# A change to a kernel

A Trainium2 kernel in raw Bass. Each change is traced through the code before it is run; then its result is given, and at the end why.

## The inputs

From the reference program:

~~~python
kernel_name = 'mk_seq_postln_d2_jaxref_r8_8f329f'
~~~

The reference program's inputs, by name, type and shape:

~~~text
L0_attn_x: float32 [2, 1024, 256]
L0_attn_w_qkv: float32 [256, 768]
L0_attn_w_out: float32 [256, 256]
L0_attn_ln_scale: float32 [16]
L0_attn_ln_bias: float32 [16]
L0_ffn_gate_w: float32 [2, 256]
L0_ffn_w_gate: float32 [2, 1024, 256]
L0_ffn_w_up: float32 [2, 1024, 256]
L0_ffn_w_down: float32 [2, 256, 1024]
L1_attn_Wq: float32 [256, 256]
L1_attn_bq: float32 [256]
L1_attn_Wk: float32 [256, 256]
L1_attn_bk: float32 [256]
L1_attn_Wv: float32 [256, 256]
L1_attn_bv: float32 [256]
L1_attn_Wo: float32 [256, 256]
L1_attn_bo: float32 [256]
L1_ffn_gate_w: float32 [256, 32]
L1_ffn_wg: float32 [32, 256, 96]
L1_ffn_wu: float32 [32, 256, 96]
L1_ffn_wd: float32 [32, 96, 256]
L1_ffn_sg: float32 [256, 192]
L1_ffn_su: float32 [256, 192]
L1_ffn_sd: float32 [192, 256]
~~~

## The kernel

This version passes the check below. Parts that the changes do not touch are left out, as marked.

~~~python
from contextlib import ExitStack
from itertools import count, zip_longest
import numpy as np
import concourse.bass as bass
from concourse import mybir
F32 = mybir.dt.float32
F32R = mybir.dt.float32r
BF16 = mybir.dt.bfloat16
ALU = mybir.AluOpType
ACT = mybir.ActivationFunctionType
X_AXIS = mybir.AxisListType.X
XY_AXES = mybir.AxisListType.XY
P = 128
BATCH, SEQ, CH = 2, 1024, 256
TILES = SEQ // P
HALF = TILES // 2
ALL_TILES = BATCH * TILES
KB = CH // P
BANK = 512
QCH = 512
EPS = 1e-5
WEIGHTS_AHEAD = 2
# ... lines 23 to 26 left out
class Signal:
    def __init__(self, sem, engine, step=1):
        self.sem, self.engine, self.step, self.at, self.sent = sem, engine, step, {}, 0
# ... lines 30 to 33 left out
    def by(self, *name):
        self.sent += self.step
        assert self.at[name] == self.sent, name
        return self.sem
class Queue:
    def __init__(self, eng):
        self.eng, self.reached = eng, {}
    def wait_ge(self, signal, *name):
        value = signal.at[name]
        if self.reached.get(signal.sem, 0) < value:
            self.eng.wait_ge(signal.sem, value)
# ... lines 45 to 54 stand in the diff
class Attention:
    def __init__(self, layer, heads, softmax, buf):
        self.layer, self.heads, self.softmax = layer, heads, softmax
        self.d = d = CH // heads
        self.rows = 32 if softmax else 64
        self.group = P // self.rows
        self.groups = heads // self.group
        self.quads = heads // 4
# ... lines 63 to 73 left out
        self.xt_hi = self.xt[:, 0:KB * SEQ].rearrange("p (k n) -> p k n", k=KB)
        self.xt_lo = self.xt[:, KB * SEQ:].rearrange("p (k n) -> p k n", k=KB)
        self.q_rows = buf("q_rows", [P, 2, TILES * P], F32R)
# ... lines 77 to 92 stand in the diff
        return slice(h % self.group * self.rows, (h % self.group + 1) * self.rows)
    def pieces(self, rows, slot):
        return rows[:, slot, :].rearrange("p (t h f) -> p t h f", t=TILES, h=self.group)
class Experts:
    def __init__(self, layer, groups, n_experts, buf):
        self.layer, self.groups, self.n = layer, groups, n_experts
        T = BATCH * SEQ
        E = n_experts
        self.xt_hi = buf("fxt_hi", [P, KB, T], F32R)
        self.xt_lo = buf("fxt_lo", [P, KB, T], F32R)
        self.parts = {n: (buf(f"{n}_hi", [P, 2, 1024], F32R), buf(f"{n}_lo", [P, 2, 1024], F32R))
                      for n in ("gate", "up", "down")}
# ... lines 105 to 129 left out
    def weights(self, name, n, j, k, slot):
        f0, width, tiles, kind = self.groups[n]
        at = k * width * tiles + j * width
        return tuple(p[:, slot, at:at + width] for p in self.parts[name])
OUT = 6 * BANK
ROUTER_BANKS = (2 * BANK, 5 * BANK)
MAX_PLANS = {
# ... lines 137 to 140 left out
    5: (((5, 2, 6, 0),), 8),
    6: (((6, 3, 7, 0),), 8),
    7: (((7, 4, 8, 0),), 8),
# ... lines 144 to 150 stand in the diff
def first_query(c, key):
    return max(key - 4 * c, 0) * P
def cut_places(A, g, t0, t1, which, half, slot):
    rows, slot = (A.q_rows, slot) if which == 0 else (A.k_rows, 0)
# ... lines 155 to 159 left out
def products(pe, dst, lhs, rhs, last=True):
# ... lines 161 to 163 left out
    for i, (a, c) in enumerate(terms):
        inst = pe.matmul(dst, a, c, start=i == 0, stop=last and i == len(terms) - 1)
# ... lines 166 to 168 left out
def build_program(nc, ins, out):
    ctx = ExitStack()
    with ctx:
        def sb(name, shape, dt=F32, stack=ctx):
            return stack.enter_context(nc.sbuf_tensor(name, shape, dt))
        def signal(name, engine, step=1):
            return Signal(ctx.enter_context(nc.semaphore(name)), engine, step)
        psum = ctx.enter_context(nc.psum_tensor("psum", [P, 8 * BANK], F32))
        def pair_of_banks(slot, n=1024):
            return psum[:, slot * 1024:slot * 1024 + n]
# ... lines 179 to 215 left out
        scored = signal("scored", "PE")
# ... lines 217 to 226 left out
        dve_set = signal("dve_set", "DVE")
        dve_cut = signal("dve_cut", "DVE")
        rotating = signal("rotating", "DVE")
        max_known = signal("max_known", "DVE")
# ... lines 231 to 241 left out
        def walk(work_of):
            latest = {}
            def do(unit, **what):
                if unit in work_of:
                    work_of[unit](**what)
            def mark(sig, *name):
                latest[sig.engine] = sig.event(*name)
                return latest[sig.engine]
            def fence():
# ... lines 251 to 256 stand in the diff
            def plan_to_channels(name, tiles, hi, lo, ready, free):
                slot, slot_free = pairs.take()
                mark(turned, *name)
# ... lines 260 to 262 left out
                do("to_channels", name=name, tiles=tiles, hi=hi, lo=lo, ready=ready, free=free, slot=slot,
                   slot_free=slot_free)
# ... lines 265 to 281 left out
            def plan_attention(A, start):
                L, poly = A.layer, not A.softmax
# ... lines 284 to 299 left out
                if L == 0:
                    for name in ("bias0", "bias1", "pick"):
                        loading(name)
                    for i in range(7):
# ... lines 304 to 313 stand in the diff
                        part()
                def x_to_channels(b, c, free):
                    cols = slice(c * 512, (c + 1) * 512)
                    return plan_to_channels(("x", L, b, c), [x[:, b * TILES + 4 * c + i, :] for i in range(4)],
                                            A.xt_hi[:, :, cols], A.xt_lo[:, :, cols], x_ready[2 * b + c], free)
                for b in range(BATCH):
                    before = before_next if b else start
                    xt_done = [first_chunk if b else x_to_channels(b, 0, before), x_to_channels(b, 1, before)]
                    qk_done, u_free = [()] * TILES, {}
                    def project(t):
                        slot, slot_free = pairs.take()
# ... lines 325 to 363 left out
                    def cut_parts(g, t0=0, t1=TILES, hurry=False):
# ... lines 365 to 369 left out
                        def step(which, half):
                            waits = (*qk_done[t0:t1], *rows_clear, *free,
# ... lines 372 to 384 left out
                            do("cut", A=A, g=g, t0=t0, t1=t1, hurry=hurry, which=which, half=half, slot=slot, name=name,
                               waits=waits)
# ... lines 387 to 390 left out
                    def turn(g, t0=0, t1=TILES):
                        slot, _, done = group[g]
                        if t0 == 0:
                            q_slot, q_free = qt_ring[0].take()
                            qt_at[g] = (q_slot, q_free, [])
                        q_slot, q_free, q_ready = qt_at[g]
                        if t0 == 0:
                            kt_at[g] = (*kt_ring.take(), [])
                        k_slot, k_free, k_ready = kt_at[g]
                        halves = range(t0 // 4, t1 // 4)
                        q_pair, q_pair_free = pairs.take()
                        mark(turned, "q", L, b, g, t0)
                        q_out = mark(act_copied, "qt", L, b, g, t0)
                        pairs.give(q_pair, q_out)
                        q_ready.append(q_out)
                        k_pair, k_pair_free = pairs.take()
                        k_gone = mark(turned, "k", L, b, g, t0)
                        if poly and t1 == TILES:
                            q_ring.give(slot, k_gone)
                        k_out = mark(act_copied, "kt", L, b, g, t0)
                        pairs.give(k_pair, k_out)
                        k_ready.append(k_out)
                        do("turn", A=A, b=b, g=g, t0=t0, t1=t1, slot=slot, done=done, q_slot=q_slot, q_free=q_free,
                           q_pair=q_pair, q_pair_free=q_pair_free, k_pair=k_pair, k_pair_free=k_pair_free,
                           k_slot=k_slot, k_free=k_free, before=before)
                        for half in halves:
# ... lines 417 to 437 stand in the diff
                        mark(pool_cut, "max", b, g, half, 0)
                        max_done["cut", g] = mark(pool_cut, "max", b, g, half)
                        do("cut_max", A=A, b=b, g=g, half=half, slot=group[g][0], known=max_done[g])
                    def turn_max(g, half):
                        slot = group[g][0]
                        pair, pair_free = pairs.take()
                        gone = mark(turned, "max", b, g, half)
                        if half:
                            q_ring.give(slot, gone)
                        else:
                            qt_at["max", g] = (*qt_ring[1].take(), [])
                        q_slot, q_free, q_ready = qt_at["max", g]
                        q_out = mark(act_copied, "max", b, g, half)
                        pairs.give(pair, q_out)
                        q_ready.append(q_out)
                        do("turn_max", A=A, b=b, g=g, half=half, slot=slot, pair=pair, pair_free=pair_free, q_slot=q_slot,
                           q_free=q_free, before=before)
# ... lines 455 to 461 stand in the diff
                        if closes:
                            if c == 0:
                                o_turn[quad] = (*oc_ring.take(), [])
# ... lines 465 to 474 stand in the diff
                        for h0 in (0, 2):
                            slot, slot_free = pairs.take()
                            if A.softmax:
                                q_slot, _, q_ready = qt_at["max", quad]
                                q_slot, q_ready, g = 2 + q_slot, (q_ready[c],), quad
                            else:
                                g = 2 * quad + h0 // 2
                                q_slot, _, q_ready = qt_at[g]
                            k_slot, _, k_ready = kt_at[g]
# ... lines 484 to 486 left out
                            on_pool = c == 1 and step == 3 and h0 == 0
                            if poly:
                                done = mark(pool_raised if on_pool else raised, L, b, quad, c, step, h0)
                            ready.append(done)
# ... lines 491 to 500 stand in the diff
                                masked = mark(pool_raised, L, b, quad, c, step, "masked", key)
# ... lines 502 to 508 stand in the diff
                            weigh()
                        oc, _, o_ready = o_turn[quad]
                        pair, pair_free = pairs.take()
# ... lines 512 to 521 left out
                    def turn_out(c, ready):
                        cols = slice(c * 512, (c + 1) * 512)
# ... lines 524 to 526 left out
                    def project_out(c):
                        slot, slot_free = pairs.take()
# ... lines 529 to 562 left out
                    else:
                        for g in (0, 1):
                            cut(g, HALF, TILES, hurry=True)
                            turn(g, HALF, TILES)
                    for quad in range(A.quads):
# ... lines 568 to 594 stand in the diff
                                for n in range(4):
                                    between.append((at + 0.8 * n, lambda g=g, n=n, parts=parts: (
                                        parts.extend(cut_parts(g) if n == 0 else []), parts[n]())))
                                between.append((at + 3.75, lambda g=g: turn(g)))
                        if quad == A.quads - 1:
                            half_done = []
                            between.append((5.5, lambda q=quad: half_done.append(normalize(q, 0, HALF))))
                            between.append((7, lambda: turn_out(0, half_done[0])))
# ... lines 603 to 609 stand in the diff
                                next(half_steps, None)
                        for _, what in between:
                            what()
                    while due:
# ... lines 614 to 624 left out
            def plan_experts(F, start):
# ... lines 626 to 631 left out
                def weight_parts(n):
# ... lines 633 to 638 left out
                    def cut(i, name, low):
# ... lines 640 to 644 left out
                        do("cut_weights", F=F, n=n, i=i, name=name, low=low, slot=box["slot"],
                           waits=(box["in"], *box["free"], *start))
# ... lines 647 to 650 left out
                xt_done = []
                for c in range(4):
                    cols = slice(c * 512, (c + 1) * 512)
# ... lines 654 to 660 stand in the diff
                comb_done, coef_ready, picks_ready = [], [], []
                if E != 2:
                    mark(dve_set, "score", L)
                    mark(dve_set, "comb", L)
# ... lines 665 to 668 left out
                def logits_parts():
# ... lines 670 to 678 left out
                    do("turn_logits", F=F, waits=(*read[0], *read[1]), start=start)
# ... lines 680 to 689 left out
                def routing_many():
# ... lines 691 to 714 left out
                    for c in range(4):
                        mark(turned, "comb", L, c)
                        done = mark(act_copied, L, "comb", c)
                        do("turn_comb", F=F, c=c, waits=(comb_done[c - 2],) if c > 1 else free)
# ... lines 719 to 804 left out
        def _(sync):
# ... lines 806 to 845 left out
            def bring_weights(F, n, free):
                f0, width, tiles, _ = F.groups[n]
                cols = width * tiles
# ... lines 849 to 864 left out
            walk(dict(begin=begin, attention_setup=attention_setup, bias_setup=bias_setup, router_setup=router_setup,
                     picks_setup=picks_setup, bring_weights=bring_weights, store=store))
            q.wait_ge(stored, ALL_TILES // 4 - 1)
# ... lines 868 to 873 stand in the diff
                return inst
            def to_channels(name, tiles, ready, slot, slot_free, **_):
                q.wait_ge(*ident_in)
                for e in (*ready, *slot_free):
# ... lines 878 to 880 left out
            def project(A, b, t, slot, slot_free, xt_done, w_ready, **_):
                cols = slice(t * P, (t + 1) * P)
                base = slot * 1024
# ... lines 884 to 887 left out
                for k in range(KB):
                    for a, w in ((A.xt_hi, A.w_hi), (A.xt_hi, A.w_lo), (A.xt_lo, A.w_hi)):
# ... lines 890 to 892 left out
                        inst = pe.matmul(psum[:, base + 512:base + 768], a[:, k, cols], w[:, k, 512:768],
                                         start=opens, stop=closes)
                if A.softmax:
                    q.wait_ge(pool_set, "bias", 6)
                    pe.matmul(psum[:, base:base + 512], ones[:], bias_rows[:, 0:512], start=False, stop=True)
                    inst = pe.matmul(psum[:, base + 512:base + 768], ones[:], bias_rows[:, 512:768],
                                     start=False, stop=True)
                inst.then_inc(projected.by(A.layer, b, t), 1)
            def turn(A, b, g, t0, t1, slot, done, q_pair, q_pair_free, k_pair, k_pair_free, **_):
                tiles = range(t0, t1)
                for e in (*done[0], *q_pair_free):
                    q.wait_ge(*e)
                transposes(pair_of_banks(q_pair), [A.q_rows[:, slot, t * P:(t + 1) * P].bitcast(F32) for t in tiles]
                           ).then_inc(turned.by("q", A.layer, b, g, t0), 1)
                for e in (*done[1], *k_pair_free):
# ... lines 908 to 929 stand in the diff
                inst.then_inc(max_scored.by(b, g, plan, h0), 1)
            def turn_max(A, b, g, half, slot, pair, pair_free, **_):
                q.wait_ge(pool_cut, "max", b, g, half)
                for e in pair_free:
                    q.wait_ge(*e)
# ... lines 935 to 941 stand in the diff
                masked = A.softmax and keys[0][0] >= 4 * c
                for n, (key, at) in enumerate(keys):
                    q0 = first_query(c, key)
                    early = max(0, q0 + 2 * P - QCH) if not masked else 0
                    for h in (h0, h0 + 1):
                        base = slot * 1024 + (h - h0) * 512 + at
                        rows = A.head_rows(h)
# ... lines 949 to 954 stand in the diff
                        bank = psum[:, slot * 1024 + (h - h0) * 512:slot * 1024 + (h - h0 + 1) * 512]
# ... lines 956 to 964 stand in the diff
                for n, (key, at) in enumerate(steps[step][0]):
                    q0 = first_query(c, key)
                    for h in range(4):
                        col = (4 * quad + h) * (A.d + 1)
                        inst = pe.matmul(psum[32 * h:32 * h + 32, bank + q0:bank + QCH], A.v[:, key, col:col + 32],
                                         A.probs[:, slot, h, at:at + QCH - q0], start=step == 0,
                                         stop=step == len(steps) - 1)
                inst.then_inc(weighed.by(A.layer, b, quad, c, step), 1)
# ... lines 973 to 977 left out
            def project_out(A, b, c, slot, slot_free, turned_out, wo_ready, **_):
                base = slot * 1024
# ... lines 980 to 990 left out
                inst.then_inc(projected.by(A.layer, b, "out", c), 1)
# ... lines 992 to 1001 left out
            def turn_logits(F, waits, **_):
                E = F.n
                for e in waits:
# ... lines 1005 to 1008 left out
                inst.then_inc(turned.by(F.layer, "logits"), 1)
            def turn_comb(F, c, waits):
                bank = (2 + 3 * (c % 2)) * BANK
                q.wait_ge(routed, F.layer, "share", 4)
                for e in waits:
# ... lines 1014 to 1035 left out
            def down(F, n, c, j, slot, w_slot, w_ready, first, last, out_free, **_):
# ... lines 1037 to 1041 left out
                for a, w in ((F.hid_hi, w_hi), (F.hid_hi, w_lo), (F.hid_lo, w_hi)):
                    q.wait_ge(*((act_cut if a is F.hid_hi else pool_cut), F.layer, n, c, j))
# ... lines 1044 to 1047 left out
                inst.then_inc(downed.by(F.layer, n, c, j), 1)
# ... lines 1049 to 1052 left out
        def _(act):
# ... lines 1054 to 1063 left out
            def to_channels(name, hi, free, slot, **_):
# ... lines 1065 to 1067 left out
                copy(hi, pair_of_banks(slot).rearrange("p (k n) -> p k n", k=KB)).then_inc(act_cut.by(*name), 1)
# ... lines 1069 to 1086 left out
            def cut(A, g, t0, t1, hurry, which, half, slot, name, waits):
# ... lines 1088 to 1090 left out
                for e in waits:
# ... lines 1092 to 1096 left out
            def turn(A, b, g, t0, t1, q_slot, q_free, q_pair, k_pair, k_slot, k_free, before, **_):
                cols, n = slice(t0 * P, t1 * P), (t1 - t0) * P
                q.wait_ge(turned, "q", A.layer, b, g, t0)
                for e in (*q_free, *before):
                    q.wait_ge(*e)
                copy(A.qt[:, q_slot, cols], pair_of_banks(q_pair, n)).then_inc(act_copied.by("qt", A.layer, b, g, t0), 1)
                q.wait_ge(turned, "k", A.layer, b, g, t0)
                for e in k_free:
                    q.wait_ge(*e)
                copy(A.kt[:, k_slot, cols], pair_of_banks(k_pair, n)).then_inc(act_copied.by("kt", A.layer, b, g, t0), 1)
            def turn_max(A, b, g, half, pair, q_slot, q_free, before, **_):
                q.wait_ge(turned, "max", b, g, half)
                for e in (*q_free, *before):
                    q.wait_ge(*e)
                copy(A.qt[:, 2 + q_slot, half * 512:(half + 1) * 512], pair_of_banks(pair, 512)
                     ).then_inc(act_copied.by("max", b, g, half), 1)
            def scores(A, b, quad, c, step, h0, p_slot, p_free, slot, qk_done, **_):
                view, dst = scored_view(A, c, step, h0, p_slot, slot)
                q.wait_ge(scored, A.layer, b, quad, c, step, h0)
                for e in (*p_free, *qk_done):
                    q.wait_ge(*e)
                act.activation(dst, view, ACT.Exp if A.softmax else ACT.Square
                               ).then_inc(exped.by(A.layer, b, quad, c, step, h0), 1)
            def weigh(A, b, quad, c, step, closes, oc, oc_free, **_):
                if not closes:
                    return
# ... lines 1123 to 1129 stand in the diff
                t0, t1 = 4 * g, 4 * g + 4
                q.wait_ge(normed, *names[2])
                act.activation(ln_sd[:, t0:t1], ln_sd[:, t0:t1], ACT.Sqrt).then_inc(rooted.by(*names[2]), 1)
# ... lines 1133 to 1140 left out
            def logits(F, c, start, **_):
                base = ROUTER_BANKS[c % 2]
# ... lines 1143 to 1147 left out
            def route_two(F):
                q.wait_ge(routed, F.layer, "before exp", 1)
# ... lines 1150 to 1173 left out
        def _(dve):
            q = Queue(dve)
            def begin():
# ... lines 1177 to 1179 left out
                dve.tensor_copy(later_bf[:], later[:]).then_inc(dve_set.by("masks"), 1)
            def attention_setup(A, start, **_):
# ... lines 1182 to 1186 left out
                if A.softmax:
                    q.wait_ge(pool_set, "k", L)
                    dve.memset(A.pieces(A.k_rows, 0)[:, :, :, 3 * A.d:3 * A.d + 2].bitcast(F32), 1.0
                               ).then_inc(dve_set.by("k", L), 1)
# ... lines 1191 to 1261 left out
            def cut(A, g, t0, t1, hurry, which, half, slot, name, waits):
# ... lines 1263 to 1268 left out
                                      ).then_inc(dve_cut.by(*name, 1), 1)
                elif A.softmax and which == 0:
                    for e in waits:
# ... lines 1272 to 1306 stand in the diff
                q.wait_ge(exped, A.layer, b, quad, c, step, h0)
                dve.tensor_tensor(dst, dst, dst, ALU.mult).then_inc(raised.by(A.layer, b, quad, c, step, h0), 1)
            def normalize(A, b, quad, t0, t1, pair, before, **_):
# ... lines 1310 to 1320 left out
            def project_out(A, b, c, slot, x_before, **_):
# ... lines 1322 to 1326 left out
                dve.tensor_tensor(xs, pair_of_banks(slot), xs, ALU.add).then_inc(added.by(A.layer, g), 1)
            def norm_moments(g, names, ready):
# ... lines 1329 to 1333 left out
                inst.then_inc(normed.by(*names[0]), 1)
# ... lines 1335 to 1337 left out
                inst.then_inc(normed.by(*names[1]), 1)
# ... lines 1339 to 1341 left out
            def norm_scale(g, names):
# ... lines 1343 to 1349 left out
                inst.then_inc(normed.by(*names[4]), 1)
            def picks_setup(F, start):
                for e in start:
                    q.wait_ge(*e)
                dve.memset(F.score[:], -1.0).then_inc(dve_set.by("score", F.layer), 1)
                dve.memset(F.comb_rows[:].bitcast(F32), 0.0).then_inc(dve_set.by("comb", F.layer), 1)
            def turn_logits(F, start, **_):
                E = F.n
# ... lines 1358 to 1362 left out
            def route_two(F):
                L, E = F.layer, F.n
                wide = [P, ALL_TILES, E]
                q.wait_ge(routed, L, "logits")
                dve.tensor_tensor(F.top[:], F.logits[:, :, 0], F.logits[:, :, 1], ALU.max
                                  ).then_inc(routed.by(L, "before exp", 0), 1)
                q.wait_ge(routed, L, "before exp", 0)
                dve.tensor_tensor(F.prob[:], F.logits[:], F.top[:].unsqueeze(2).to_broadcast(wide), ALU.subtract
                                  ).then_inc(routed.by(L, "before exp", 1), 1)
# ... lines 1372 to 1387 left out
            def route_score(F):
# ... lines 1389 to 1392 left out
                q.wait_ge(dve_set, "score", L)
                dve.reciprocal(F.score[:, :, 0:F.n], F.logits[:]).then_inc(routed.by(L, "score"), 1)
            def route_best(F, half):
# ... lines 1396 to 1398 left out
                inst.then_inc(routed.by(F.layer, "best", half), 1)
            def route_rest(F, half):
# ... lines 1401 to 1407 left out
                inst.then_inc(routed.by(L, "rest", half), 1)
            def route_pick(F):
                L, E = F.layer, F.n
# ... lines 1411 to 1416 left out
                dve.tensor_reduce(F.tot[:], F.comb[:], X_AXIS, ALU.add).then_inc(routed.by(L, "pick", 2), 1)
            def route_share(F):
                L, E = F.layer, F.n
# ... lines 1420 to 1428 left out
                q.wait_ge(dve_set, "comb", L)
# ... lines 1430 to 1473 left out
        def _(pool):
# ... lines 1475 to 1491 left out
            def bias_setup():
                def step(i, inst):
                    inst.then_inc(pool_set.by("bias", i), 1)
# ... lines 1495 to 1524 left out
            def cut(A, g, t0, t1, hurry, which, half, slot, name, waits):
# ... lines 1526 to 1528 left out
                for e in waits:
# ... lines 1530 to 1543 left out
            def cut_max(A, b, g, half, slot, known):
                t0, t1 = half * 4, half * 4 + 4
                nm = A.neg_max[:, g % 2, 0, t0:t1, :].unsqueeze(3)
                at = A.pieces(A.q_rows, slot)[:, t0:t1, :, 3 * A.d:3 * A.d + 1]
                at_lo = A.pieces(A.q_rows, slot)[:, t0:t1, :, 3 * A.d + 1:3 * A.d + 2]
                q.wait_ge(*known)
                copy(at, nm).then_inc(pool_cut.by("max", b, g, half, 0), 1)
                q.wait_ge(pool_cut, "max", b, g, half, 0)
                pool.tensor_tensor(at_lo, nm, at.bitcast(F32), ALU.subtract).then_inc(pool_cut.by("max", b, g, half), 1)
                q.wait_ge(pool_cut, "max", b, g, half)
            def scores(A, b, quad, c, step, h0, p_slot, slot, on_pool, **_):
                if A.softmax or not on_pool:
                    return
                view, dst = scored_view(A, c, step, h0, p_slot, slot)
                q.wait_ge(exped, A.layer, b, quad, c, step, h0)
                pool.tensor_tensor(dst, dst, dst, ALU.mult).then_inc(pool_raised.by(A.layer, b, quad, c, step, h0), 1)
                q.wait_ge(pool_raised, A.layer, b, quad, c, step, h0)
# ... lines 1561 to 1606 left out
    both = [np.stack([t * scale, t], 1).astype(np.float32) for t in (cos, sin)]
# ... lines 1608 to 1662 left out
~~~

## The check

Each version is built for the chip and then run in the instruction-level simulator with its race detector on. The run must end, and the outputs must be finite and agree with the reference within bounds. A version can fail by a data race, a semaphore race, a deadlock, NaN or inf, wrong values, a read of memory that it has not written, or a refusal by the build. The simulator fills memory that was never written with NaN and refuses most reads of bytes that still belong to an earlier tile.

## Change 1, to the kernel above

~~~diff
--- before.py
+++ after.py
@@ -45,10 +45,10 @@
             self.reached[signal.sem] = value
 class Ring:
     def __init__(self, n):
-        self.free, self.at = [()] * n, 0
+        self.free, self.at, self.n = [()] * n, 0, n
     def take(self):
         slot = self.at
-        self.at = (self.at + 1) % len(self.free)
+        self.at = (self.at + 1) % self.n
         return slot, self.free[slot]
     def give(self, slot, *events):
         self.free[slot] = events
@@ -77,16 +77,18 @@
         self.k_rows = buf("k_rows", [P, 1, TILES * P], F32R)
         self.qt = buf("qt", [P, 4, SEQ], F32R)
         self.kt = buf("kt", [P, 4, SEQ], F32R)
-        self.probs = buf("probs", [P, WEIGHTS_AHEAD + 2, 4, QCH])
+        self.probs = buf("probs", [P, WEIGHTS_AHEAD + 3, 4, QCH])
         self.o_cols = buf("o_cols", [P, 2, SEQ])
         self.ao = buf("ao", [P, TILES, CH])
         self.o_rcp = buf("o_rcp", [P, 2, TILES, 4])
         if softmax:
-            self.neg_max = buf("neg_max", [P, 3, 2, TILES, 4])
+            self.neg_max = buf("neg_max", [P, 2, 2, TILES, 4])
         else:
             self.qk_scale = buf("qk_scale", [P, d])
             self.qk_bias = buf("qk_bias", [P, d])
             self.mom = self.o_cols[:, 1, 0:ROTATING * 8 * heads].rearrange("p (u m g) -> p u m g", u=ROTATING, m=4)
+    def out_bank(self, c):
+        return (7 if self.softmax else 6 + c) * BANK
     def rotated(self, u, which):
         return self.probs[:, u // 2, 2 * (u % 2) + which, :]
     def head_rows(self, h):
@@ -144,7 +146,9 @@
     8: (((7, 0, 4, 0),), 0),
     9: (((4, 0, 2, 0), (6, 0, 3, 1)), 0),
 }
-FIRST_PLANS, LATER_PLANS = (3, 0, 1), (4, 5, 6, 7, 8, 9)
+FIRST_PLANS, LATER_PLANS = (3, 0, 1), (8, 9, 4, 5, 6, 7)
+PLAN_OF_STEP = (3, 0, 1, 8, 9, None, 4, 5, 6, 7)
+MAX_BANK = 4
 def key_steps(c):
     d = 4 * c
     return [([(key, 0)], QCH) for key in range(d + 1)] + [([(d + 3, 3 * P), (d + 1, 0)], QCH), ([(d + 2, 0)], 2 * P)]
@@ -251,6 +255,7 @@
                 return tuple(latest.values())
             norm_count = count()
             pairs = Ring(3)
+            singles = Ring(3)
             o_free = [(), ()]
             x_ready = [()] * (ALL_TILES // 4)
             stage_free = [()]
@@ -304,10 +309,15 @@
                         done = mark(pool_set, "bias", i)
                     do("bias_setup")
                     stage_free[0] = (wo_ready, done)
-                q_ring, probs_ring, oc_ring = Ring(2), Ring(WEIGHTS_AHEAD + 2), Ring(2)
+                q_ring, probs_ring, oc_ring = Ring(2), Ring(WEIGHTS_AHEAD + 3), Ring(2)
                 kt_ring = Ring(4)
                 qt_ring = (Ring(2), Ring(2)) if A.softmax else (Ring(4),)
                 k_turned = [(), ()]
+                if A.softmax:
+                    pairs.n, pairs.at = 2, 0
+                    for slot, free in enumerate((pairs.free[2], pairs.free[2], (*o_free[0], *o_free[1]))):
+                        singles.give(slot, *free)
+                    o_free[1] = o_free[0] = (*o_free[0], *o_free[1])
                 norms_due = []
                 def norm():
                     for part in plan_norm(norms_due.pop(0)):
@@ -417,21 +427,23 @@
                             k_turned[half] = (k_gone,)
                     max_done = {}
                     def max_units(plans=FIRST_PLANS + LATER_PLANS):
-                        return [(plan, h0) for plan in plans for h0 in (0, 2)]
-                    def max_unit(g, unit):
-                        plan, h0 = unit
-                        slot, slot_free = pairs.take()
+                        return [(plan, h0) for plan in plans for h0 in (2, 0)]
+                    def max_places(g, plan, h0):
                         q_slot, _, q_ready = qt_at[g]
                         k_slot, _, k_ready = kt_at[g]
+                        cut_before = (max_done["cut", g - 2],) if ("cut", g - 2) in max_done else ()
+                        taken = [singles.take() for _ in range(2)]
                         gone = mark(max_scored, b, g, plan, h0)
-                        known = mark(max_known, b, g, plan, h0)
-                        pairs.give(slot, known)
-                        cut_before = (max_done["cut", g - 2],) if ("cut", g - 2) in max_done else ()
-                        do("max_unit", A=A, b=b, g=g, plan=plan, h0=h0, slot=slot, q_slot=q_slot, k_slot=k_slot,
-                           waits=(*slot_free, *q_ready, *k_ready, *cut_before), before=before)
-                        if unit == (LATER_PLANS[-1], 2):
+                        for i, (slot, _) in enumerate(taken):
+                            max_done[g] = mark(max_known, b, g, plan, h0 + i)
+                            singles.give(slot, max_done[g])
+                        if (plan, h0) == (LATER_PLANS[-1], 0):
                             qt_ring[0].give(q_slot, gone)
-                        max_done[g] = known
+                        return dict(g=g, plan=plan, h0=h0, banks=tuple(MAX_BANK + slot for slot, _ in taken),
+                                    free=tuple(free for _, free in taken), q_slot=q_slot, k_slot=k_slot,
+                                    rows_ready=(*q_ready, *k_ready, *cut_before))
+                    def max_unit(g, unit):
+                        do("max_unit", A=A, b=b, before=before, maxima=max_places(g, *unit))
                     def cut_max(g, half):
                         if half:
                             max_done[g] = mark(max_known, b, g, "both")
@@ -455,7 +467,8 @@
                     due, o_turn = [], {}
                     def weigh():
                         quad, c, step, slot, ready = due.pop(0)
-                        bank_free = o_free[c] if step == 0 else ()
+                        bank = 0 if A.softmax else c
+                        bank_free = o_free[bank] if step == 0 else ()
                         done = mark(weighed, L, b, quad, c, step)
                         probs_ring.give(slot, done)
                         closes, oc, oc_free = step == len(key_steps(c)) - 1, None, ()
@@ -465,10 +478,13 @@
                             oc, oc_free = o_turn[quad][0:2]
                             o_out = mark(act_copied, "o", L, b, quad, c)
                             o_turn[quad][2].append(o_out)
-                            o_free[c] = (o_out,)
+                            o_free[bank] = (o_out,)
                         do("weigh", A=A, b=b, quad=quad, c=c, step=step, slot=slot,
                            waits=(*ready, *bank_free), closes=closes, oc=oc, oc_free=oc_free)
-                    def weights(quad, c, step):
+                    def weigh_due():
+                        while due and len(due) >= WEIGHTS_AHEAD + (A.softmax and due[0][2] == 0):
+                            weigh()
+                    def weights(quad, c, step, maxima=((), ())):
                         keys, w = key_steps(c)[step]
                         p_slot, p_free = probs_ring.take()
                         ready = []
@@ -491,10 +507,16 @@
                             if c == 1 and step == len(key_steps(c)) - 1 and (poly or h0):
                                 kt_ring.give(k_slot, gone)
                                 qt_ring[-1].give(q_slot % 2 if A.softmax else q_slot, gone)
+                            units = maxima[h0 // 2]
                             do("scores", A=A, b=b, quad=quad, c=c, step=step, h0=h0, p_slot=p_slot, p_free=p_free,
                                slot=slot, slot_free=slot_free, q_slot=q_slot, k_slot=k_slot,
-                               rows_ready=(*q_ready, *k_ready), qk_done=tuple(qk_done), on_pool=on_pool)
+                               rows_ready=(*q_ready, *k_ready), qk_done=tuple(qk_done), on_pool=on_pool,
+                               before=before, maxima=max_places(*units[0]) if units else None)
+                            for unit in units[1:]:
+                                max_unit(unit[0], unit[1:])
                             if h0 == 0:
+                                if A.softmax:
+                                    weigh_due()
                                 yield
                         if keys[0][0] >= 4 * c and poly:
                             for key, _ in keys:
@@ -502,7 +524,7 @@
                             do("mask_weights", A=A, b=b, quad=quad, c=c, step=step, p_slot=p_slot, ready=tuple(ready))
                             ready = [masked]
                         due.append((quad, c, step, p_slot, tuple(ready)))
-                        if len(due) > WEIGHTS_AHEAD:
+                        if poly and len(due) > WEIGHTS_AHEAD:
                             weigh()
                     def normalize(quad, t0=0, t1=TILES):
                         while due and due[0][0] == quad and due[0][1] * 4 < t1:
@@ -568,27 +590,27 @@
                         between = [(4, norm)] if norms_due and quad < 2 else []
                         if quad:
                             between.append((2.5, lambda q=quad - 1: normalize(q)))
+                        beside = [[] for _ in range(2 * len(PLAN_OF_STEP))]
                         if A.softmax:
-                            begin = 0 if quad else 2.5
-                            if not quad:
-                                units = max_units(LATER_PLANS)
-                                for n, unit in enumerate(units):
-                                    between.append((n * begin / len(units), lambda unit=unit: max_unit(0, unit)))
+                            if quad:
+                                for n, plan in enumerate(PLAN_OF_STEP):
+                                    if plan is not None and quad + 1 < A.quads:
+                                        for half in range(2):
+                                            beside[2 * n + half].append((quad + 1, plan, 2 - 2 * half))
+                            else:
+                                for n, unit in enumerate(max_units(LATER_PLANS)):
+                                    beside[n // 2].append((0, *unit))
+                                for n, unit in enumerate(max_units()):
+                                    beside[6 + (n // 2 if n < 8 else n - 4)].append((1, *unit))
                                 between.append((1.5, lambda: turn(1)))
-                            between.append((begin, lambda q=quad: cut_max(q, 1)))
-                            between.append((2.5 if quad else 3, lambda q=quad: turn_max(q, 1)))
+                            between.append((0 if quad else 2.5, lambda q=quad: cut_max(q, 1)))
+                            between.append((2 if quad else 2.9, lambda q=quad: turn_max(q, 1)))
                             if quad + 2 < A.quads:
                                 between.append((3.5, lambda q=quad + 2: cut(q)))
-                                between.append((7.5, lambda q=quad + 2: turn(q)))
+                                between.append((7, lambda q=quad + 2: turn(q)))
                             if quad + 1 < A.quads:
-                                units = max_units()
-                                for n, unit in enumerate(units):
-                                    between.append((0.25 + begin + n * (9.5 - begin) / len(units),
-                                                    lambda q=quad + 1, unit=unit: max_unit(q, unit)))
-                                    if unit == (FIRST_PLANS[-1], 2):
-                                        between.append((0.25 + begin + (n + 0.5) * (9.5 - begin) / len(units),
-                                                        lambda q=quad + 1: cut_max(q, 0)))
-                                between.append((8.5, lambda q=quad + 1: turn_max(q, 0)))
+                                between.append((2.5 if quad else 5, lambda q=quad + 1: cut_max(q, 0)))
+                                between.append((5 if quad else 8, lambda q=quad + 1: turn_max(q, 0)))
                         elif quad + 1 < A.quads:
                             for g, at in ((2 * quad + 2, 0), (2 * quad + 3, 3.5)):
                                 parts = []
@@ -603,7 +625,7 @@
                             between.append((8.5, lambda: project_out(0)))
                         between.sort(key=lambda p: p[0])
                         for n, (c, step) in enumerate((c, step) for c in range(SEQ // QCH) for step in range(len(key_steps(c)))):
-                            half_steps = weights(quad, c, step)
+                            half_steps = weights(quad, c, step, beside[2 * n:2 * n + 2])
                             for at in (n, n + 0.5) if A.softmax else (n, n):
                                 while between and between[0][0] <= at:
                                     between.pop(0)[1]()
@@ -654,7 +676,8 @@
                     xt_done.append(plan_to_channels(("fx", L, c), [x[:, 4 * c + i, :] for i in range(4)],
                                                     F.xt_hi[:, :, cols], F.xt_lo[:, :, cols], x_ready[c], start))
                 banks = Ring(2)
-                all_pairs = tuple(e for free in pairs.free for e in free)
+                pairs.n, pairs.at = 3, 0
+                all_pairs = tuple(e for free in (*pairs.free, *singles.free) for e in free)
                 for slot in range(2):
                     banks.give(slot, *all_pairs)
                 out_free = [tuple(e for free in o_free for e in free) + all_pairs]
@@ -868,6 +891,7 @@
         @block.tensor
         def _(pe):
             q = Queue(pe)
+            scored_max = [None]
             def transposes(dst, tiles):
                 for i, tile in enumerate(tiles):
                     inst = pe.transpose(dst[:, i * P:(i + 1) * P], tile, ident[:])
@@ -908,22 +932,35 @@
                     q.wait_ge(*e)
                 transposes(pair_of_banks(k_pair), [A.k_rows[:, 0, t * P:(t + 1) * P].bitcast(F32) for t in tiles]
                            ).then_inc(turned.by("k", A.layer, b, g, t0), 1)
-            def max_unit(A, b, g, plan, h0, slot, q_slot, k_slot, waits, **_):
+            def max_unit(A, b, maxima, **_):
+                score_maxima(A, maxima, range(2))
+                mask_maxima(A, b, maxima)
+            def score_maxima(A, maxima, which):
+                g, plan, h0, banks, free, q_slot, k_slot, rows_ready = maxima.values()
                 parts, masked = MAX_PLANS[plan]
-                for e in waits:
-                    q.wait_ge(*e)
-                q.wait_ge(dve_set, "masks")
-                for n, (tile, k0, k1, at) in enumerate(parts):
-                    for h in (h0, h0 + 1):
-                        base = slot * 1024 + (h - h0) * 512 + at * P
-                        rows = A.head_rows(h)
-                        inst = pe.matmul(psum[:, base:base + (k1 - k0) * P],
-                                         A.qt[rows, q_slot, tile * P:(tile + 1) * P], A.kt[rows, k_slot, k0 * P:k1 * P],
-                                         start=n == 0 or not masked, stop=not masked, skip_group_check=True)
+                for e in rows_ready:
+                    q.wait_ge(*e)
+                for n in which:
+                    if n < len(parts):
+                        tile, k0, k1, at = parts[n]
+                        for i in range(2):
+                            for e in free[i]:
+                                q.wait_ge(*e)
+                            rows = A.head_rows(h0 + i)
+                            base = banks[i] * BANK + at * P
+                            scored_max[0] = pe.matmul(
+                                psum[:, base:base + (k1 - k0) * P], A.qt[rows, q_slot, tile * P:(tile + 1) * P],
+                                A.kt[rows, k_slot, k0 * P:k1 * P], start=n == 0 or not masked, stop=not masked,
+                                skip_group_check=True)
+            def mask_maxima(A, b, maxima):
+                g, plan, h0, banks = [maxima[name] for name in ("g", "plan", "h0", "banks")]
+                masked = MAX_PLANS[plan][1]
                 blocks = [n for n in range(4) if masked >> n & 1]
+                inst = scored_max[0]
                 if blocks:
-                    for h in (h0, h0 + 1):
-                        bank = psum[:, slot * 1024 + (h - h0) * 512:slot * 1024 + (h - h0 + 1) * 512]
+                    q.wait_ge(dve_set, "masks")
+                    for i in range(2):
+                        bank = psum[:, banks[i] * BANK:(banks[i] + 1) * BANK]
                         dst = bank.rearrange("p (s n) -> p s n", s=4)[:, blocks[0]:blocks[-1] + 1:3, :]
                         inst = pe.matmul(dst, ident_bf[:], later_bf[:, 0, :].unsqueeze(1).to_broadcast([P, len(blocks), P]),
                                          start=False, stop=True, skip_group_check=True)
@@ -935,7 +972,7 @@
                 transposes(pair_of_banks(pair), [A.q_rows[:, slot, t * P:(t + 1) * P].bitcast(F32)
                                                  for t in range(half * 4, half * 4 + 4)]
                            ).then_inc(turned.by("max", b, g, half), 1)
-            def scores(A, b, quad, c, step, h0, slot, slot_free, q_slot, k_slot, rows_ready, **_):
+            def scores(A, b, quad, c, step, h0, slot, slot_free, q_slot, k_slot, rows_ready, maxima, **_):
                 keys, w = key_steps(c)[step]
                 for e in (*slot_free, *rows_ready):
                     q.wait_ge(*e)
@@ -949,6 +986,10 @@
                         inst = pe.matmul(psum[:, base - early:base + QCH - q0], A.kt[rows, k_slot, key * P:(key + 1) * P],
                                          A.qt[rows, q_slot, c * QCH + q0 - early:(c + 1) * QCH],
                                          start=n == 0 or not masked, stop=not masked, skip_group_check=True)
+                    if n == len(keys) - 1 and not masked:
+                        inst.then_inc(scored.by(A.layer, b, quad, c, step, h0), 1)
+                    if maxima:
+                        score_maxima(A, maxima, range(n, n + 1 if n < len(keys) - 1 else 2))
                 if masked:
                     q.wait_ge(dve_set, "masks")
                     for h in (h0, h0 + 1):
@@ -956,9 +997,11 @@
                         dst = bank.rearrange("p (s n) -> p s n", s=4)[:, 0:3 * len(keys) - 2:3, :]
                         inst = pe.matmul(dst, ident_bf[:], later_bf[:, 1, :].unsqueeze(1).to_broadcast([P, len(keys), P]),
                                          start=False, stop=True, skip_group_check=True)
-                inst.then_inc(scored.by(A.layer, b, quad, c, step, h0), 1)
+                    inst.then_inc(scored.by(A.layer, b, quad, c, step, h0), 1)
+                if maxima:
+                    mask_maxima(A, b, maxima)
             def weigh(A, b, quad, c, step, slot, waits, **_):
-                bank = (6 + c) * BANK
+                bank = A.out_bank(c)
                 steps = key_steps(c)
                 for e in waits:
                     q.wait_ge(*e)
@@ -1123,7 +1166,7 @@
                 q.wait_ge(weighed, A.layer, b, quad, c, step)
                 for e in oc_free:
                     q.wait_ge(*e)
-                bank = (6 + c) * BANK
+                bank = A.out_bank(c)
                 copy(A.o_cols[:, oc, c * QCH:(c + 1) * QCH], psum[:, bank:bank + QCH]
                      ).then_inc(act_copied.by("o", A.layer, b, quad, c), 1)
             def norm_root(g, names):
@@ -1272,35 +1315,29 @@
                         q.wait_ge(*e)
                     dve.memset(A.pieces(A.q_rows, slot)[:, t0:t1, :, 3 * A.d:3 * A.d + 2].bitcast(F32), 0.0
                                ).then_inc(dve_cut.by(*name, 2), 1)
-            def max_unit(A, b, g, plan, h0, slot, before, **_):
+            def max_unit(A, b, before, maxima):
+                g, plan, h0, banks = [maxima[name] for name in ("g", "plan", "h0", "banks")]
+                parts = MAX_PLANS[plan][0]
                 q.wait_ge(max_scored, b, g, plan, h0)
                 for e in before:
                     q.wait_ge(*e)
-                both = pair_of_banks(slot).rearrange("p (h n) -> p h n", h=2)
-                flat = A.neg_max[:, :, :, :, :].rearrange("p s u t h -> p (s u t h)")
-                def place(tile, k1):
-                    return (g % 2 * 2 + (0 if k1 == tile + 1 else 1)) * 4 * TILES + tile * 4 + h0
-                parts = MAX_PLANS[plan][0]
-                if plan == 1:
-                    to = [place(tile, k1) for tile, k0, k1, at in reversed(parts)]
-                    n = to[1] - to[0]
-                    inst = dve.tensor_reduce(
-                        flat[:, to[0]:to[0] + 2 * n].rearrange("p (s n) -> p s n", s=2)[:, :, 0:2],
-                        both.rearrange("p h (s n) -> p s h n", s=2), X_AXIS, ALU.max, negate=True)
-                else:
+                for i in range(2):
+                    bank = psum[:, banks[i] * BANK:(banks[i] + 1) * BANK]
                     for tile, k0, k1, at in parts:
                         cols = 1 if (tile, at) in ((0, 0), (4, 0)) and len(parts) == 2 else k1 - k0
-                        to = place(tile, k1)
-                        inst = dve.tensor_reduce(flat[:, to:to + 2], both[:, :, at * P:(at + cols) * P], X_AXIS, ALU.max,
-                                                 negate=True)
-                inst.then_inc(max_known.by(b, g, plan, h0), 1)
+                        last = k1 == tile + 1
+                        inst = dve.tensor_reduce(A.neg_max[:, g % 2, 0 if last else 1, tile, h0 + i:h0 + i + 1],
+                                                 bank[:, at * P:(at + cols) * P], X_AXIS, ALU.max, negate=True)
+                    inst.then_inc(max_known.by(b, g, plan, h0 + i), 1)
             def cut_max(A, b, g, half, **_):
                 if half:
                     nm = A.neg_max[:, g % 2, 0, HALF:TILES, :]
-                    q.wait_ge(max_known, b, g, LATER_PLANS[-1], 2)
+                    q.wait_ge(max_known, b, g, LATER_PLANS[-1], 1)
                     dve.tensor_tensor(nm, nm, A.neg_max[:, g % 2, 1, HALF:TILES, :], ALU.min
                                       ).then_inc(max_known.by(b, g, "both"), 1)
-            def scores(A, b, quad, c, step, h0, p_slot, slot, on_pool, **_):
+            def scores(A, b, quad, c, step, h0, p_slot, slot, on_pool, before, maxima, **_):
+                if maxima:
+                    max_unit(A, b, before, maxima)
                 if A.softmax or on_pool:
                     return
                 view, dst = scored_view(A, c, step, h0, p_slot, slot)
~~~

### Trace

1. The diff, in order:
 - `Ring` gets `self.n`, so its modulus can shrink.
 - `probs` grows from 4 to 5 slots. `neg_max` loses one of its 3 leading slots. `out_bank` gives bank 7 for softmax and 6+c for poly.
 - `LATER_PLANS` becomes (8,9,4,5,6,7). `PLAN_OF_STEP` and `MAX_BANK = 4` are new.
 - A new `singles` ring has 3 slots. Softmax limits `pairs` to 2 slots and hands over their free events.
 - `max_unit` planning becomes `max_places`: two single banks per unit, one `max_known` count per head.
 - `weigh` uses one o bank for softmax. `weigh_due` moves to mid-step.
 - `weights` takes `maxima` and passes them into `scores`.
 - The quad schedule puts maximum units in `beside[]`, while `cut_max` and `turn_max` stay in `between`.
 - Experts restore `pairs.n = 3` and add the singles' events.
 - PE splits into `score_maxima` and `mask_maxima`, interleaved with scores. ACT uses `out_bank`. DVE reduces bank by bank, and `cut_max` waits on `(LATER_PLANS[-1], 1)`.

2. Banks. Softmax pairs are slots 0 and 1, banks 0 to 3. Singles are `MAX_BANK + slot`, banks 4, 5 and 6. Output is bank 7. These are disjoint. Singles 0 and 1 inherit `pairs.free[2]` (old banks 4 and 5). Single 2 inherits both `o_free` entries (old banks 6 and 7), and bank 7 gets the same union. The handover is closed by the `singles.give(slot, *free)` loop and the line after it.

3. Experts. `all_pairs` now covers `(*pairs.free, *singles.free)`, and `out_free` adds `o_free`. Bank 6, used by single 2, and bank 7 are therefore both guarded before OUT is written. Closed by those lines.

4. Probs ring. Is a slot taken before its weigh is recorded? For softmax, `weigh_due` leaves at most 2 entries (2 only if the head is step 0), and the step then appends one, giving 3. The next step takes a fourth slot out of 5. The user five steps back has been weighed. Closed for softmax. Poly keeps at most 2 after weighing, also fine. Growth is 4·512·4 = 8192 bytes per partition, less 256 for `neg_max`. The whole total cannot be formed, because many buffers are in left-out lines.

5. Output bank shared by c=0 and c=1. `weigh` for c=1, step 0 waits on `o_free[0]`, which is `act_copied "o"` for c=0. ACT's copy waits on the closing `weighed` of c=0, planned earlier. There is no cycle, and `start=step == 0` restarts each quadrant after the copy.

6. New operands. The reduction writes a [P,1] slice of `neg_max` in SBUF and reads PSUM through one input, which is legal for the Vector engine. The increment follows the last part of each bank. Where a plan has two parts, the earlier reduction is ahead of it on the same engine's strict FIFO.

7. Half-step order. `key_steps(0)` has 3 steps and `key_steps(1)` has 7, so n runs 0 to 9. Each n makes `weights(quad, c, step, beside[2 * n:2 * n + 2])`. For `at` in (n, n+0.5) the loop first pops every `between` entry with time `<= at`, then calls `next(half_steps, None)`. The generator runs its h0=0 body, issues `do("scores")` with `maxima[0]`, and yields; the second `next` runs h0=2 with `maxima[1]`. So:
 - at 0: entries up to 0, then beside[0]
 - at 0.5: entries up to 0.5, then beside[1]
 - at 2: entries up to 2, then beside[4]
 - at 2.5: entries up to 2.5, then beside[5]
 - at 9.5: remaining due entries, then beside[19]

8. Quad 0, the later plans of group 0. `max_units(LATER_PLANS)` gives 6·2 = 12 units, put in `beside[n // 2]`: units 0,1 in beside[0], units 4,5 in beside[2], and units 10,11, which are (7,2) and (7,0), in beside[5]. `between` holds `(0 if quad else 2.5, lambda q=quad: cut_max(q, 1))`. By step 7 this is popped at 2.5, before beside[5]. Does `cut_max` need these units?

9. DVE `cut_max` for half 1 issues `q.wait_ge(max_known, b, g, LATER_PLANS[-1], 1)`, that is (b, 0, 7, 1). The name is marked by `max_places` for (7, h0=0), i=1, the last mark of unit 11. The only producer is DVE's own `max_unit`, `inst.then_inc(max_known.by(b, g, plan, h0 + i), 1)`, issued in the `max_unit` call that comes after the `scores` call of beside[5]. That call follows `cut_max` on DVE's stream.

10. Counts for b=0, taking the six first-plan units of group 0 as issued before the quad loop (their lines are left out). First units: 6·2 = 12. Later units 0 to 9: 20 more, so 32 sent. `cut_max` marks "both" as 33. Unit 10 marks 34 and 35; unit 11 marks 36 and 37. DVE therefore waits for 37 with 32 sent. A different starting offset moves both numbers equally.

11. Could the lookup fail instead, or the queue skip the wait? The sync block walks the same plan before DVE does and has no `cut_max` action, so the names are marked before DVE's walk. The body of `event` is left out, but `by` checks `self.at[name] == self.sent`, so values are fixed by plan order. `reached` is below 37, so the wait is emitted. Vector instructions are strict FIFO by the Trainium skill's tensor-engine page, and the wait stands in DVE's own stream. No later DVE reduction can pass it, and no other engine increments `max_known`.

12. Did the former schedule have this? The later units sat in `between` at n·2.5/12, at most 2.29, and sorted ahead of `cut_max` at 2.5. Moving them to `beside` lost that order.

13. Other places. For quad ≥ 1, `cut_max(q + 1, 0)` is at 2.5, while `PLAN_OF_STEP[2] = 1` puts (q+1, 1, 2) in beside[4] and (q+1, 1, 0) in beside[5]. The pool copy's `known` then covers only heads 2 and 3 of plan 1. Heads 0 and 1 are read stale, with the reduction unordered against the pool read. In quad 0, `cut_max(1, 0)` at 5 is sound: the six first units sit in beside[6..8], ending at step 4's first half. `turn(1)` at 1.5 precedes beside[6]. These `cut_max` entries come after the stall.

14. Weighing. The DVE self-wait of steps 8 to 10 happens on every schedule, in quad 0 of the first batch of the softmax layer. After it `max_known` stops, the singles are never freed, and PE and pool stop behind it. The missing order in step 13 would be a race or stale values, but it is met only in later quads. The forecast is a deadlock.

Verdict before the run: it deadlocks (chance of passing: 4 in 100).

### Result

The version deadlocked.

~~~text
DeadlockException: Deadlock detected!
simulate(): machine quiescent with 35 timeline(s) still parked — deadlock:
  core 0 I-100: parked on SemWait { wait: SyncWait { sync_type: semaphore, id: 122, ant_name: Some("added"), wait_mode: sem_ge_imm, wait_value: Some(72), wait_reg: None }, receive_overhead_ns: 0 }
  core 0 I-13261: parked on SemWait { wait: SyncWait { sync_type: semaphore, id: 102, ant_name: Some("turned"), wait_mode: sem_ge_imm, wait_value: Some(73), wait_reg: None }, receive_overhead_ns: 8 }
  core 0 I-16109: parked on SemWait { wait: SyncWait { sync_type: semaphore, id: 119, ant_name: Some("max_known"), wait_mode: sem_ge_imm, wait_value: Some(37), wait_reg: None }, receive_overhead_ns: 7 }
[cut]
~~~

## Trying a fix

Steps 8 to 10 found this fault: I-16109 is parked on `max_known` at 37, the count of (b, 0, 7, 1), while the units that bring it stand behind `cut_max(0, 1)` on DVE. Step 13's early `cut_max(q + 1, 0)` is the same slip; both entries must follow beside[5] and precede their `turn_max`.

~~~diff
--- before.py
+++ after.py
@@ -604,5 +604,5 @@
                                     beside[6 + (n // 2 if n < 8 else n - 4)].append((1, *unit))
                                 between.append((1.5, lambda: turn(1)))
-                            between.append((0 if quad else 2.5, lambda q=quad: cut_max(q, 1)))
+                            between.append((0 if quad else 2.6, lambda q=quad: cut_max(q, 1)))
                             between.append((2 if quad else 2.9, lambda q=quad: turn_max(q, 1)))
                             if quad + 2 < A.quads:
@@ -610,5 +610,5 @@
                                 between.append((7, lambda q=quad + 2: turn(q)))
                             if quad + 1 < A.quads:
-                                between.append((2.5 if quad else 5, lambda q=quad + 1: cut_max(q, 0)))
+                                between.append((2.6 if quad else 5, lambda q=quad + 1: cut_max(q, 0)))
                                 between.append((5 if quad else 8, lambda q=quad + 1: turn_max(q, 0)))
                         elif quad + 1 < A.quads:
~~~

An entry at 2.6 is popped at 3, after beside[5] and ahead of `turn_max(0, 1)` at 2.9, so DVE issues counts up to 37 before its wait, and the copy for q + 1 covers plan 1's last head. `q_ready[1]` still exists before step 3. No space changes. The remaining risk is a race or left-out handover hidden by the early stall, such as in the shared output bank; it looks small beside the ordering now restored. Chance of passing: 84 in 100.

The patched version passed the check.

The pass confirms that the wait of `cut_max(0, 1)` no longer stands ahead of its own increments; the patched version was not run on a chip. The patch cures the stall and adds no wait; each moved entry is popped at 3, after the second half-step of step 2, and the units in `beside` stay. One number given before the run was wrong: with the units first, unit 11 ends at count 36, which is what `cut_max(0, 1)` now waits for, and its own "both" is 37, raised after the wait. The second hunk follows from the code, but no run tested it alone, so it is not proven. The printed code shows no other place to mend.

## Why change 1 failed

The loop pops every `between` entry with time `<= at` before it runs that half-step's `beside` list, so an entry at 2.5 precedes `beside[5]`. That order comes from the code; that nothing behind a parked DVE wait can raise its count rests on the strict FIFO that the Trainium skill gives VectorE. A chip would hang as well (not run).

Before the change the later units stood in `between` at no more than 2.29, and `cut_max(q + 1, 0)` was timed half a unit after `(FIRST_PLANS[-1], 2)`, then the last first-plan unit.

The trace in hindsight. Steps 7 to 10 decided it, and they hold: the half-step order, the `cut_max` entry ahead of `beside[5]`, and a wait for a count that only later DVE work raises. Step 10 rested on left-out lines for the six early units of group 0; the printed 37 agrees with that count. Step 11 rested in part on the unseen body of `event`, and the parked wait shows it was emitted. The second fault, in step 13, was never met in a run, since the stall comes first; the patched version removes it by placing that entry after (q+1, 1, 0).

To carry over. When work moves from a time-sorted list into a per-step list, check on which side of an equal time each remaining entry is popped, and that every wait an engine makes on its own counter comes after the instruction that raises it. Also check that a recorded last event is taken after all the units it must cover.
